# A change to a kernel

A Trainium2 kernel in Tile. Each change is traced through the code before it is run; then its result is given, and at the end why.

## The inputs

From the reference program:

~~~python
kernel_name = 'mk_gnn_resnorm_d1_gnn_r8_98109c'
_drawn_inputs = setup_inputs
def setup_inputs(seed: int=0):
    np.random.seed(seed)
    _w = jnp.asarray
    def _rec_inputs():
        import jax
        import jax.numpy as jnp
        _gk = jax.random.key(seed)
        x = -8.776e-05 + 1 * jax.random.normal(jax.random.fold_in(_gk, 1), (12500, 128), jnp.float32)
        src = jax.random.randint(jax.random.fold_in(_gk, 2), (400000,), 0, 12500, jnp.int32)
        dst = jnp.minimum((12500 * jax.random.uniform(jax.random.fold_in(_gk, 3), (400000,)) ** 2.0).astype(jnp.int32), 99999)
        _o = jnp.argsort(dst, stable=True)
        src = src[_o]
        dst = dst[_o]
        edge_weight = jax.random.uniform(jax.random.fold_in(_gk, 12), (400000,), jnp.float32, 0.0, 12)
        return (x, src, dst, edge_weight)
    x, src, dst, edge_weight = _rec_inputs()
    def _L0_gnn_setup():
        import jax, jax.numpy as jnp
        import numpy as np
        import math
        N_ATOMS = 5000
        HIDDEN = 128
        NUM_RBF = 50
        CUTOFF = 10.0
        N_EDGES = 80000
        key = jax.random.key(seed)
        ks = jax.random.split(key, 12)
        s = lambda fan_in: 1.0 / np.sqrt(fan_in)
        inp = {'h': jax.random.normal(ks[0], (N_ATOMS, HIDDEN), dtype=jnp.float32), 'edge_index': jax.random.randint(ks[1], (2, N_EDGES), 0, N_ATOMS, dtype=jnp.int64), 'distances': jax.random.uniform(ks[2], (N_EDGES,), dtype=jnp.float32) * 12.0, 'fw1': jax.random.uniform(ks[3], (NUM_RBF, HIDDEN), jnp.float32, -s(NUM_RBF), s(NUM_RBF)), 'fb1': jnp.zeros((HIDDEN,), jnp.float32), 'fw2': jax.random.uniform(ks[4], (HIDDEN, HIDDEN), jnp.float32, -s(HIDDEN), s(HIDDEN)), 'fb2': jnp.zeros((HIDDEN,), jnp.float32), 'pw': jax.random.uniform(ks[5], (HIDDEN, HIDDEN), jnp.float32, -s(HIDDEN), s(HIDDEN)), 'pb': jnp.zeros((HIDDEN,), jnp.float32), 'mw1': jax.random.uniform(ks[6], (HIDDEN, HIDDEN), jnp.float32, -s(HIDDEN), s(HIDDEN)), 'mb1': jnp.zeros((HIDDEN,), jnp.float32), 'mw2': jax.random.uniform(ks[7], (HIDDEN, HIDDEN), jnp.float32, -s(HIDDEN), s(HIDDEN)), 'mb2': jnp.zeros((HIDDEN,), jnp.float32)}
        return inp
    _L0_gnn_all = _L0_gnn_setup()
    _L0_gnn_in = {k: v for k, v in _L0_gnn_all.items() if k in ('fw1', 'fb1', 'fw2', 'fb2', 'pw', 'pb', 'mw1', 'mb1', 'mw2', 'mb2')}
    del _L0_gnn_all
    return {'x': x, 'src': src, 'dst': dst, 'edge_weight': edge_weight, 'L0_gnn_fw1': _L0_gnn_in['fw1'], 'L0_gnn_fb1': _L0_gnn_in['fb1'], 'L0_gnn_fw2': _L0_gnn_in['fw2'], 'L0_gnn_fb2': _L0_gnn_in['fb2'], 'L0_gnn_pw': _L0_gnn_in['pw'], 'L0_gnn_pb': _L0_gnn_in['pb'], 'L0_gnn_mw1': _L0_gnn_in['mw1'], 'L0_gnn_mb1': _L0_gnn_in['mb1'], 'L0_gnn_mw2': _L0_gnn_in['mw2'], 'L0_gnn_mb2': _L0_gnn_in['mb2']}
def setup_inputs(seed=0):
    import zlib
    import numpy as np
    out = dict(_drawn_inputs(seed))
    spreads = {'L0_gnn_fb1': (0.0, 0.8),
     'L0_gnn_fb2': (0.0, 0.346),
     'L0_gnn_pb': (0.0, 0.432),
     'L0_gnn_mb1': (0.0, 0.512),
     'L0_gnn_mb2': (0.0, 0.1)}
    factors = {'edge_weight': 4.688, 'L0_gnn_fw1': 8.0, 'L0_gnn_fw2': 7.36, 'L0_gnn_pw': 3.245}
    for name, (base, spread) in spreads.items():
        noise = np.random.default_rng([zlib.crc32(name.encode()), seed]).standard_normal(out[name].shape)
        drawn = base * np.exp(spread * noise) if base else spread * noise
        out[name] = jnp.asarray(drawn.astype(out[name].dtype))
    for name, factor in factors.items():
        out[name] = (out[name] * factor).astype(out[name].dtype)
    return out
~~~

## The kernel

This version passes the check below. Parts that the changes do not touch are left out, as marked.

~~~python
import math
from contextlib import ExitStack
import concourse.bass as bass
import concourse.tile as tile
from concourse import mybir
from concourse.bass import ds
from concourse.masks import make_identity
from concourse._compat import with_exitstack
F32 = mybir.dt.float32
BF16 = mybir.dt.bfloat16
I32 = mybir.dt.int32
AF = mybir.ActivationFunctionType
OP = mybir.AluOpType
AX = mybir.AxisListType
PSUM = bass.MemoryType.PSUM
DRAM = bass.MemoryType.DRAM
P = 128
CUTOFF = 10.0
NUM_RBF = 50
KR = NUM_RBF + 1
LN_EPS = 1e-5
W = 128
QT = 4
QE = QT * P
WS = 500
SB = 14
RB = 8
ROWS = (180, 435, 500, 512, 512, 512, 474)
CAPS = (58, 124, 136, 136, 136, 136, 132)
QB = (0, 7, 26, 48, 70, 93, 115, 141)
NC_ = len(QB) - 1
WIDE_C = 4
NQ = QB[-1]
AHEAD = 3
AHEAD_X = 4
FROM_X = 8
GOT = 8
LATER = 40, 4
CLEARED = 3000
CLEAR_Q = 28
CLEAR_C = 2
PACK_US = 1.5
DONE = (0.162, 5)
NODES = 70
@with_exitstack
def kernel_body(
# ... lines 47 to 59 left out
    mb1: bass.AP,
    mw2: bass.AP,
    mb2: bass.AP,
    out: bass.AP,
):
    nc = tc.nc
    N, H = x.shape
    E = src.shape[0]
    R_MAX = max(ROWS)
    NT = -(-N // P)
    NP = 2 * NQ
    MW = 2 * (NQ * QE + QE)
    CLEAR = (0, 128 * P, 384 * P, MW)
    assert H == P == W and GOT == LATER[1] + 4 and E == P * sum(ROWS) and E % P == 0 and W <= N <= 1 << SB
    assert R_MAX < 1 << (32 - RB - SB) and MW % P == 0 and len(CAPS) == len(ROWS) == NC_
    assert all(cap <= r for cap, r in zip(CAPS, ROWS))
    width = CUTOFF / NUM_RBF * 0.5
    keep = ctx.enter_context(tc.tile_pool(name="keep", bufs=1))
    dram = ctx.enter_context(tc.tile_pool(name="dram", bufs=1, space=DRAM))
    work = ctx.enter_context(tc.tile_pool(name="work", bufs=2))
    ps = ctx.enter_context(tc.tile_pool(name="ps", bufs=2, space=PSUM))
    x_sb = {}
    def load_x(t0, name="x4", bufs=8):
        t = work.tile([P, 4, H], F32, name=name, bufs=bufs)
        node_dma(t0, t, x, False)
        x_sb[t0] = t
    def rows(t0, n=4):
        return [min(P, N - t * P) for t in range(t0, min(t0 + n, NT))]
    def alike(r):
        full = sum(1 for m in r if m == P)
        return [v for v in ((0, full, P), (full, len(r) - full, r[-1])) if v[1]]
    def node_dma(t0, sb, dr, store):
        for a, m, k in alike(rows(t0)):
            d = dr[(t0 + a) * P:(t0 + a) * P + m * k].rearrange("(t p) f -> p t f", p=k)
            s = sb[:k, a:a + m]
            nc.sync.dma_start(d, s) if store else nc.sync.dma_start(s, d)
    raw = {}
    def load_rows(c):
        raw[c] = []
        for name, ap, dt in (("r_d", edge_weight, I32), ("r_dst", dst, I32), ("r_src", src, I32)):
            t = work.tile([P, R_MAX], dt, name=name, bufs=2)[:, :ROWS[c]]
            v = ap[P * sum(ROWS[:c]):P * sum(ROWS[:c + 1])].rearrange("(r l) -> r l", r=P)
            nc.sync.dma_start(t, v if ap is not edge_weight else v.bitcast(I32))
            raw[c].append(t)
    order = ctx.enter_context(tc.manual_schedule())
    ident = keep.tile([P, P], F32, name="ident")
    make_identity(nc, ident)
    iota_i = keep.tile([P, WS], I32, name="iota_i")
    nc.gpsimd.iota(iota_i, pattern=[[1, WS]], base=0, channel_multiplier=0)
    part_i = keep.tile([P, 1], I32, name="part_i")
    nc.gpsimd.iota(part_i, pattern=[[0, 1]], base=0, channel_multiplier=1)
    zero_i = keep.tile([P, 376], I32, name="zero_i")
    nc.gpsimd.memset(zero_i, 0)
    packed = dram.tile([3, MW], I32, name="packed")
    def clear_packed(k, eng):
        a, b = CLEAR[k:k + 2]
        for i in range(3):
            v = packed[i, a:b].rearrange("(p w) -> p w", p=P)
            for w0 in range(0, (b - a) // P, 376):
                n = min(376, (b - a) // P - w0)
                eng.dma_start(v[:, w0:w0 + n], zero_i[:, :n])
    clear_packed(0, nc.gpsimd)
    aggT = keep.tile([P, N], F32, name="aggT")
    to_clear = [(n0, min(n0 + WS, N)) for n0 in range(0, N, WS)]
    def clear(pieces=1, to=N):
        while pieces and to_clear and to_clear[0][0] < to:
            a, b = to_clear.pop(0)
            nc.scalar.activation(aggT[:, a:b], iota_n[:, :b - a], AF.Copy, scale=0.0)
            pieces -= 1
    def row(ap):
        return ap.rearrange("(o f) -> o f", o=1)
    def load(name, shape, ap, eng=nc.sync):
        t = keep.tile(shape, F32, name=name)
        eng.dma_start(t, ap)
        return t
    def load_bias(name, ap, eng=nc.sync):
        return load(name + "_f", [96, H], row(ap).to_broadcast([96, H]), eng)
# ... lines 137 to 139 left out
    for t0 in range(0, 4 * AHEAD_X, 4):
        load_x(t0)
    w1_sb = keep.tile([P, H], F32, name="w1_sb")
    fb2_f, mb1_f, mb2_f = (keep.tile([96, H], F32, name=k) for k in ("fb2_f", "mb1_f", "mb2_f"))
    fw2_sb, mw1_sb, mw2_sb = (keep.tile([H, H], F32, name=k)
# ... lines 145 to 150 left out
    half_pi = keep.tile([P, 1], F32, name="half_pi")
    nc.vector.memset(half_pi, math.pi / 2)
    warm = keep.tile([P, 1], F32, name="warm")
    nc.scalar.copy(warm, half_pi)
    ones = keep.tile([P, P], F32, name="ones")
    nc.vector.memset(ones, 1.0)
    ones_b = keep.tile([96, QE], BF16, name="ones_b")
    nc.vector.memset(ones_b, 1.0)
    bias_b = {}
    for name in ("pb", "fb2", "mb1", "mb2"):
        bias_b[name] = keep.tile([96, 4, H], BF16, name=name + "_b")
        nc.vector.memset(bias_b[name], 0.0)
    took = keep.tile([P, NC_], F32, name="took")
    nc.vector.memset(took, 0.0)
    low = keep.tile([P, NC_], F32, name="low")
    nc.vector.memset(low, 0.0)
    iota_n = keep.tile([P, WS], F32, name="iota_n")
    nc.vector.tensor_copy(iota_n, iota_i)
    part_f = keep.tile([P, 1], F32, name="part_f")
    nc.vector.tensor_copy(part_f, part_i)
    even = keep.tile([64, 64], F32, name="even")
    nc.vector.tensor_copy(even.rearrange("p (m t) -> p m t", t=2),
                          ident[:64, 0:64:2][:, :, None].to_broadcast([64, 32, 2]))
    before = keep.tile([P, P], F32, name="before")
    nc.vector.tensor_scalar(before, iota_n[:, :P], part_f, None, op0=OP.is_gt)
    third, side, end = (keep.tile([P, 1], F32, name=k) for k in ("third", "side", "end"))
    def sides():
        nc.vector.tensor_scalar(third, part_f, -1.0, 1.0 / 3, op0=OP.add, op1=OP.mult)
        for v in (1.5, -1.5):
            nc.vector.tensor_scalar(third, third, v * (1 << 23), None, op0=OP.add)
        nc.vector.scalar_tensor_tensor(side, third, -3.0, part_f, op0=OP.mult, op1=OP.add)
        nc.vector.tensor_scalar(side, side, float(MW), None, op0=OP.mult)
        nc.vector.tensor_scalar(end, part_f, 2.0, float(2 * NQ * QE), op0=OP.mult, op1=OP.add)
    k_f, rbf_scale, rbf_bias = (keep.tile([P, 1], F32, name=k)
                                for k in ("k_f", "rbf_scale", "rbf_bias"))
    def centers():
        nc.vector.tensor_scalar(k_f, part_f, 64.0, -64.0, op0=OP.is_ge, op1=OP.mult)
        nc.vector.tensor_add(k_f, k_f, part_f)
        nc.vector.tensor_scalar(rbf_scale, k_f, float(NUM_RBF), None, op0=OP.is_lt)
        nc.vector.tensor_scalar(rbf_bias, k_f, -CUTOFF / (NUM_RBF - 1), rbf_scale,
                                op0=OP.mult, op1=OP.mult)
    def part_of(name, t, k, less=True):
        p = keep.tile([96, H], BF16, name=f"{name}_p{k}")
        nc.scalar.copy(p, t)
        nc.scalar.copy(bias_b[name][32 * k:32 * k + 1],
                       p[32 * k:32 * k + 1, None, :].to_broadcast([1, 4, H]))
        if k < 2 and less:
            nc.vector.tensor_sub(t, t, p)
        return lambda: nc.vector.tensor_sub(t, t, p)
    def rows_times(to, lT, w, bias_b, r):
        for a, c, m in alike(r):
            nc.tensor.matmul(to[:m, a:a + c, :], ones_b[:, :m], bias_b[:, :c, :], start=True,
                             stop=False)
            for k in range(a, a + c):
                nc.tensor.matmul(to[:m, k, :], lT[:, k * P:k * P + m], w, start=False,
                                 stop=(k == a + c - 1))
    srci = keep.tile([P, NP, 2], I32, name="srci")
    cut = keep.tile([P, NP, 2], F32, name="cut")
    dl = keep.tile([P, NP, 2], F32, name="dl")
    base_i = keep.tile([1, NP], I32, name="base_i")
    cnt = keep.tile([P, NC_], F32, name="cnt")
    span = keep.tile([P, NC_], F32, name="span")
    run = keep.tile([P, 1], F32, name="run")
    bad_i = keep.tile([1, 1], I32, name="bad_i")
    late_f = keep.tile([P, NC_], F32, name="late_f")
    nc.vector.memset(late_f, 0.0)
    lim = keep.tile([64, NC_], F32, name="lim")
    def limits():
        for c in range(NC_):
            nc.vector.tensor_scalar(lim[:, c:c + 1], part_f[:64], float(2 * QB[c] - DONE[1]), 0.0,
                                    op0=OP.add, op1=OP.max)
        nc.vector.scalar_tensor_tensor(lim, lim, DONE[0], lim, op0=OP.mult, op1=OP.mult)
    def done_to(p):
        return int(DONE[0] * max(p - DONE[1], 0) ** 2) - 1
    proj = dram.tile([N, H], F32, name="proj")
    near_d = dram.tile([NP, 2 * P], F32, name="near_d")
    def bank():
        return ps.tile([P, 512], F32, name="bank", bufs=4)
    def twice_silu(ph, s, t):
        nc.scalar.activation(t, ph, AF.Tanh, scale=0.5)
        nc.vector.scalar_tensor_tensor(s, t, 1.0, ph, op0=OP.add, op1=OP.mult)
    def fold(to, d, tmp, tmp_i):
        nc.vector.tensor_scalar(tmp_i, d, 1.0 / (2 * CUTOFF), None, op0=OP.mult)
        nc.vector.scalar_tensor_tensor(to, tmp_i, -2 * CUTOFF, d, op0=OP.mult, op1=OP.add)
        nc.vector.scalar_tensor_tensor(to, to, -1.0, to, op0=OP.mult, op1=OP.max)
        nc.vector.tensor_scalar(tmp, to, -1.0, 2 * CUTOFF, op0=OP.mult, op1=OP.add)
        nc.vector.tensor_tensor(to, to, tmp, OP.min)
    def cosine(to):
        nc.scalar.activation(to, to, AF.Sin, bias=half_pi[:to.shape[0]], scale=-math.pi / CUTOFF)
    LB = RB + SB
    def one(n):
        return 0.14 + 0.00112 * n
    def two_a_cycle(n):
        return 0.13 + 0.0006 * n
    clock = [4.2]
    pool = [0.0]
    there_at = {}
    summed = {}
    awake = [0.0] * NC_
    known = [0]
    fetched = [0]
    most = [FROM_X]
    times = [0]
    def fetches(until, most):
        while fetched[0] < min(most, known[0]) and pool[0] <= until:
            q = fetched[0]
            fetch(q, table=x if q < FROM_X else None)
            pool[0] = max(pool[0], summed.get(q - (GOT if q < sum(LATER) else LATER[1]), 0.0)) + 5.15
            there_at[q] = pool[0] + 2.2
            fetched[0] += 1
    def pack(c):
        if 1 < c < NC_ - 1:
            load_rows(c + 1)
        R, CAP = ROWS[c], CAPS[c]
        bits = (R - 1).bit_length()
        def rowed(dt, name, n=R, bufs=1):
            return work.tile([P, max(n, R_MAX) if n == R else max(CAPS)], dt, name=name,
                             bufs=bufs)[:, :n]
        r_d, r_dst, r_src = raw[c]
        dma = nc.gpsimd if c == 0 else nc.sync
        first = work.tile([P, 1], F32, name="first")
        nc.vector.tensor_copy(first, r_dst[:, 0:1])
# ... lines 273 to 278 left out
        nc.vector.tensor_scalar(cnt[:, c:c + 1], gone[:, R - 1:R], -1.0, float(R),
                                op0=OP.mult, op1=OP.add)
        step = rowed(I32, "step")
        nc.vector.scalar_tensor_tensor(step, drop, 0.0, gone, op0=OP.is_equal, op1=OP.mult)
        yield one(R) + 0.1
        at = bank()
        nc.tensor.matmul(at[:, 0:1], before, cnt[:, c:c + 1], start=True, stop=(c == 0))
        if c:
            nc.tensor.matmul(at[:, 0:1], ones, run, start=False, stop=True)
            nc.vector.tensor_add(run, run, cnt[:, c:c + 1])
        else:
            nc.vector.tensor_copy(run, cnt[:, 0:1])
        rel = rowed(I32, "rel")
# ... lines 292 to 295 left out
        yield two_a_cycle(R)
        nc.vector.tensor_reduce(span[:, c:c + 1], relc, AX.X, OP.max, apply_absolute_value=True)
        yield one(R)
        nodes = rowed(I32, "nodes", bufs=2)
        nc.vector.scalar_tensor_tensor(nodes, rel, SB, r_src, op0=OP.logical_shift_left,
                                       op1=OP.bitwise_or)
        yield one(R)
        nc.vector.scalar_tensor_tensor(nodes, step, LB, nodes, op0=OP.logical_shift_left,
                                       op1=OP.bitwise_or)
        yield one(R)
        for b in range(bits):
            if b == 2:
                at_f = work.tile([P, 1], F32, name="at_f")
                nc.vector.tensor_scalar(at_f, at[:, 0:1], 2.0, end, op0=OP.mult, op1=OP.min)
                at_i = work.tile([P, 1], I32, name="at_i")
                nc.vector.tensor_add(at_i, at_f, side)
                yield 0.4
            k = 1 << b
            n = min(R - k, CAP + sum(1 << j for j in range(b + 1, bits)))
            go = rowed(I32, "go")
            nc.vector.tensor_scalar(go[:, :n + k], nodes[:, :n + k], 31 - LB - b, 31,
# ... lines 317 to 319 left out
            if b < bits - 1:
# ... lines 321 to 326 left out
                nodes = after
            else:
                nc.vector.copy_predicated(nodes[:, :n], m, nodes[:, k:n + k])
            yield one(n)
            nc.vector.copy_predicated(r_d[:, :n], m, r_d[:, k:n + k])
            yield one(n)
        front = nodes[:, :CAP]
        to = rowed(I32, "to", CAP)
        nc.vector.tensor_scalar(to, front, SB, (1 << RB) - 1, op0=OP.logical_shift_right,
                                op1=OP.bitwise_and)
        nc.vector.tensor_scalar(to, to, first, None, op0=OP.add)
# ... lines 338 to 346 left out
        line = work.tile([P, max(CAPS), 2], I32, name="line", bufs=2)[:, :CAP]
# ... lines 348 to 357 left out
        awake[c] = pool[0] + (3.5 if c == 0 else 4.0)
# ... lines 359 to 365 left out
        p0, np_ = 2 * QB[c], 2 * (QB[c + 1] - QB[c])
        pair = work.tile([64, 3, 512], I32, name="pair", bufs=1)
        dma.dma_start(pair[:np_], packed[:, p0 * 512:(p0 + np_) * 512]
                          .rearrange("s (p w) -> p s w", w=512))
        awake[c] = max(awake[c], clock[0]) + 3.5
        yield 0
        def paired(dt, name):
            return work.tile([64, 256], dt, name=name, bufs=1)[:np_]
        length = paired(I32, "length")
        nc.vector.tensor_tensor(pair[:np_, 0], pair[:np_, 0], pair[:np_, 1], OP.bitwise_or)
        nc.vector.tensor_tensor(length, pair[:np_, 0, 1::2], pair[:np_, 2, 1::2], OP.bitwise_or)
        dma.dma_start(near_d[p0:p0 + np_], length.bitcast(F32))
        stored.add(c)
        two = paired(I32, "two")
        nc.vector.tensor_tensor(two, pair[:np_, 0, ::2], pair[:np_, 2, ::2], OP.bitwise_or)
        part = paired(I32, "part")
        nc.vector.tensor_scalar(part, two, SB, (1 << SB) - 1, op0=OP.logical_shift_right,
                                op1=OP.bitwise_and)
        f_src = paired(F32, "f_src")
        if c == NC_ - 1:
            spread = paired(F32, "f_cut")
            nc.vector.scalar_tensor_tensor(spread, two, float(1 << 2 * SB), iota_n[:np_, :256],
                                           op0=OP.is_lt, op1=OP.mult)
            nc.vector.tensor_add(f_src, part, spread)
            nc.vector.tensor_scalar(f_src, f_src, float(N - 1), None, op0=OP.min)
        else:
            nc.vector.tensor_scalar(f_src, part, float(N - 1), None, op0=OP.min)
        yield 2.2
        tp = bank().rearrange("p (f j e) -> p f j e", f=4, j=2)
        def later():
            if c > 1:
                awake[c] = clock[0] + 3.0
            return 0.0 if c > 1 else 0.5
        def to_places(k, f, to):
            for j in range(2):
                nc.tensor.transpose(tp[:, k, j, :np_], f[:, j * P:(j + 1) * P], ident[:np_, :np_])
            yield later()
            nc.vector.tensor_copy(to[:, p0:p0 + np_, :].rearrange("p r j -> p j r"),
                                  tp[:, k, :, :np_])
        yield from to_places(0, f_src, srci)
        clock[0] += 1.2
        if c == 0:
            pool[0] = clock[0] + 0.4
            awake[0] = math.inf
        known[0] = QB[c + 1]
        yield 0
        part = paired(I32, "part")
        nc.vector.tensor_scalar(part, two, (1 << SB) - 1, None, op0=OP.bitwise_and)
        base = work.tile([64, 1], F32, name="base")[:np_]
        nc.vector.tensor_scalar(base, part[:, 0:1], float((CLEARED if c <= CLEAR_C else N) - W),
                                None, op0=OP.min)
        yield 0.6
        if c < WIDE_C:
            nc.tensor.matmul(tp[:np_, 3, 1, 0:1], even[:np_, :np_], base, start=True, stop=True)
            yield later()
            base = work.tile([64, 1], F32, name="base")[:np_]
            nc.vector.tensor_copy(base, tp[:np_, 3, 1, 0:1])
            yield 0.7
        f_dl = paired(F32, "f_dl")
        nc.vector.tensor_scalar(f_dl, part, base, None, op0=OP.subtract)
        yield from to_places(1, f_dl, dl)
        nc.tensor.matmul(tp[0:1, 3, 0, :np_], base, ident[:np_, :np_], start=True, stop=True)
        yield later()
        nc.vector.tensor_copy(base_i[:, p0:p0 + np_], tp[0:1, 3, 0, :np_])
        yield 2.2
        mark = paired(F32, "mark")
        nc.vector.tensor_scalar(mark, two, float(1 << 2 * SB), -1.0, op0=OP.is_ge, op1=OP.mult)
        nc.vector.scalar_tensor_tensor(late_f[:np_, c:c + 1], base, lim[:np_, c:c + 1],
                                       mark[:, 0:1], op0=OP.is_lt, op1=OP.mult)
        f_cut = paired(F32, "f_cut")
        nc.vector.tensor_scalar(f_cut, length.bitcast(F32), -2 * CUTOFF, 2 * CUTOFF,
                                op0=OP.max, op1=OP.min)
        nc.scalar.activation(f_cut, f_cut, AF.Sin, scale=math.pi / (2 * CUTOFF))
        nc.scalar.activation(f_cut, f_cut, AF.Square)
        nc.vector.tensor_reduce(low[:np_, c:c + 1], length.bitcast(F32), AX.X, OP.min)
        yield 1.0
        inside = paired(F32, "inside")
        nc.vector.scalar_tensor_tensor(inside, f_dl, 0.0, mark, op0=OP.is_ge, op1=OP.mult)
        yield 0.42
        nc.vector.scalar_tensor_tensor(inside, f_dl, float(W), inside, op0=OP.is_lt, op1=OP.mult,
                                       accum_out=took[:np_, c:c + 1])
        yield 0.42
        nc.vector.scalar_tensor_tensor(f_cut, f_cut, -1.0, mark, op0=OP.add, op1=OP.mult)
        yield from to_places(2, f_cut, cut)
        yield 1.3
    xT_of = {}
    def turn(t0, x4=None):
        r = [P] * 4 if x4 is not None else rows(t0)
        n = sum(r)
        xp = bank()
        if x4 is None:
            x4 = x_sb.pop(t0)
        for k, m in enumerate(r):
            nc.tensor.transpose(xp[:, k * P:k * P + m], x4[:m, k, :], ident[:m, :m])
        xT = work.tile([P, 4 * P], F32, name="xT", bufs=3)
        nc.scalar.copy(xT[:, :n], xp[:, :n])
        xT_of[t0] = xT
    def project(t0):
        r = rows(t0)
        h = bank().rearrange("p (k f) -> p k f", k=4)
        rows_times(h, xT_of.pop(t0), pw_sb, bias_b["pb"], r)
        hp = work.tile([P, 4, H], F32, name="hp", bufs=3)
        for a, c, m in alike(r):
            nc.scalar.copy(hp[:m, a:a + c], h[:m, a:a + c])
        node_dma(t0, hp, proj, True)
    def multiply(q):
        turn("got", got_of[q])
        h = bank().rearrange("p (k f) -> p k f", k=4)
        rows_times(h, xT_of.pop("got"), pw_sb, bias_b["pb"], [P] * 4)
        nc.scalar.copy(got_of[q], h)
    d_of, rbf_of, ph_of, t_of, s_of, pu_of, got_of, pa_of, hot_of = ({} for _ in range(9))
    quad_sb = [keep.tile([P, QT, H], F32, name=f"quad{k}") for k in range(GOT)]
    def own(q, name, also):
        k = q % (4 if q >= LATER[0] + GOT else 2)
        if k > 1:
            return quad_sb[LATER[1] + 2 * also + k - 2]
        if (name, k) not in own_sb:
            own_sb[name, k] = keep.tile([P, QT, H], F32, name=f"{name}{k}")
        return own_sb[name, k]
    own_sb = {}
    def fetch(q, idx=None, table=None):
        q_at = q if q >= 0 else NQ
        got = quad_sb[q % (GOT if q_at < LATER[0] else LATER[1])]
        for j in range(QT):
            i = srci[:, 2 * q + j // 2, j % 2:j % 2 + 1] if idx is None else idx[:, j:j + 1]
            nc.gpsimd.indirect_dma_start(
                out=got[:, j, :], out_offset=None, in_=proj if table is None else table,
                in_offset=bass.IndirectOffsetOnAxis(ap=i, axis=0))
        got_of[q] = got
    def quads(o):
        return [q for q in (2 * o, 2 * o + 1) if q < NQ]
    def radial(o, lengths, eng=None):
        d = work.tile([P, QE], F32, name="d", bufs=3)
        for h, ap in enumerate(lengths):
            (eng or nc.sync).dma_start(d[h * 64:h * 64 + 64], ap.to_broadcast([64, QE]))
        d_of[o] = d, len(lengths)
    next_o = [0]
    def radials(to):
        while next_o[0] < min(to, -(-NQ // 2)):
            o = next_o[0]
            if not all(chunk_of(q) in stored for q in quads(o)):
                break
            radial(o, [near_d[2 * q:2 * q + 2].rearrange("(o p) e -> o (p e)", o=1)
                       for q in quads(o)])
            next_o[0] += 1
    def chunk_of(q):
        return max(c for c in range(NC_) if QB[c] <= q)
    def basis(o):
        d, n = d_of.pop(o)
        u = n * 64
        rbf = work.tile([P, QE], F32, name="rbf")
        nc.scalar.activation(rbf[:u], d[:u], AF.Square, bias=rbf_bias[:u], scale=rbf_scale[:u])
        nc.scalar.activation(rbf[:u], rbf[:u], AF.Exp, scale=-1.0 / (2.0 * width * width))
        rbf_of[o] = rbf, n
    def first(o):
        rbf, n = rbf_of.pop(o)
        ph = ps.tile([P, 2, QE], F32, name="ph", bufs=1)
        for h in range(n):
            p0 = h * 64
            nc.tensor.matmul(ph[:, h, :], w1_sb[p0:p0 + KR], rbf[p0:p0 + KR], start=True, stop=True)
        ph_of[o] = ph, n
    def tanh(o):
        ph, n = ph_of[o]
        t = work.tile([P, 2, QE], F32, name="t", bufs=1)
        nc.scalar.activation(t[:, :n], ph[:, :n], AF.Tanh, scale=0.5)
        t_of[o] = t
    def silu(o):
        ph, n = ph_of.pop(o)
        s = work.tile([P, 2, QE], F32, name="s")
        nc.vector.scalar_tensor_tensor(s[:, :n], t_of.pop(o)[:, :n], 1.0, ph[:, :n],
                                       op0=OP.add, op1=OP.mult)
        for h in range(n):
            s_of[2 * o + h] = s[:, h]
    def second(q):
        s = s_of.pop(q)
        pu = bank()
        nc.tensor.matmul(pu, ones_b[:, :P], bias_b["fb2"].rearrange("k j f -> k (j f)"), start=True,
                         stop=False)
        for j in range(QT):
            nc.tensor.matmul(pu[:, j * H:(j + 1) * H], s[:, j * P:(j + 1) * P], fw2_h,
                             start=False, stop=(j == QT - 1))
        pu_of[q] = pu
    def message(q):
        msg = own(q, "msg", 0)
        nc.vector.tensor_mul(msg, pu_of.pop(q).rearrange("p (j f) -> p j f", j=QT), got_of.pop(q))
        return msg
    def place(q):
        hot = own(q, "hot", 1)
        for j in range(QT):
            at = 2 * q + j // 2, slice(j % 2, j % 2 + 1)
            nc.vector.tensor_scalar(hot[:, j, :], iota_n[:, :W], dl[:, at[0], at[1]],
                                    cut[:, at[0], at[1]], op0=OP.is_equal, op1=OP.mult)
        hot_of[q] = hot
    def windows(q):
        return 1 if chunk_of(q) < WIDE_C else 2
    def sum_up(q, msg):
        hot = hot_of.pop(q)
        if q % 2 == 0:
            pa_of["two"] = ps.tile([P, 2, 2 * W], F32, name="sums", bufs=2)
        pa = pa_of[q] = pa_of["two"][:, q % 2, :]
        n = QT // windows(q)
        for j in range(QT):
            k = j // n
            nc.tensor.matmul(pa[:, k * W:(k + 1) * W], msg[:, j, :], hot[:, j, :],
                             start=(j % n == 0), stop=(j % n == n - 1))
    bases = {}
    def base_of(q, ks=(0, 1)):
        for k in ks:
            if k == windows(q):
                break
            _, v = nc.values_load_multi_w_load_instructions(
                base_i[0:1, 2 * q + k:2 * q + k + 1], engines=[mybir.EngineType.DVE],
                min_val=0, max_val=N - W,
                skip_runtime_bounds_check_because="bases are destinations, and at most N - W")
            bases[q, k] = v[0]
    def added(q):
        return max((q - 2) // 2 * 2 if q < NQ - 4 else q - 1, 0)
    def add(q):
        pa = pa_of.pop(q)
        for k in range(windows(q)):
            to = aggT[:, ds(bases.pop((q, k)), W)]
            nc.vector.tensor_add(to, to, pa[:, k * W:(k + 1) * W])
    late = {}
    z_of, zs_of, py_of, st_of = {}, {}, {}, {}
    def node_first(t0):
        n = sum(rows(t0))
        pz = bank()
        nc.tensor.matmul(pz[:, :n], bias_b["mb1"][:, 0, :], ones_b[:, :n], start=True, stop=False)
        nc.tensor.matmul(pz[:, :n], mw1_sb, aggT[:, t0 * P:t0 * P + n], start=False, stop=True)
        t = work.tile([P, QE], F32, name="zt", tag="xT", bufs=3)
        nc.scalar.activation(t[:, :n], pz[:, :n], AF.Tanh, scale=0.5)
        z_of[t0] = pz, t
    def node_silu(t0):
        n = sum(rows(t0))
        pz, t = z_of.pop(t0)
        s = work.tile([P, QE], F32, name="zs", tag="hp", bufs=3)
        nc.vector.scalar_tensor_tensor(s[:, :n], t[:, :n], 1.0, pz[:, :n], op0=OP.add, op1=OP.mult)
        zs_of[t0] = s
    def node_second(t0):
        py_of[t0] = bank().rearrange("p (k f) -> p k f", k=4)
        rows_times(py_of[t0], zs_of.pop(t0), late["mw2"], bias_b["mb2"], rows(t0))
    def node_stats(t0, st):
        r = rows(t0)
        y, py = x_sb[t0], py_of.pop(t0)
        for a, c, m in alike(r):
            nc.vector.scalar_tensor_tensor(y[:m, a:a + c], y[:m, a:a + c], 2.0, py[:m, a:a + c],
                                           op0=OP.mult, op1=OP.add)
        for k, m in enumerate(r):
            nc.vector.bn_stats(st[:m, k, :], y[:m, k, :])
    def scales(st, n):
        def tmp(name, dt=F32):
            return work.tile([P, 16], dt, name=name, bufs=1)[:, :n]
        def sts(o, a, v, b, op0, op1):
            nc.vector.scalar_tensor_tensor(o, a, v, b, op0=op0, op1=op1)
        mean, dif, v = tmp("mean"), tmp("dif"), tmp("v")
        nc.vector.tensor_add(mean, st[:, :n, 1], st[:, :n, 4])
        nc.vector.tensor_sub(dif, st[:, :n, 1], st[:, :n, 4])
        sts(dif, dif, 0.25, dif, OP.mult, OP.mult)
        nc.vector.tensor_add(v, st[:, :n, 2], st[:, :n, 5])
        sts(v, v, 1.0 / H, dif, OP.mult, OP.add)
        nc.vector.tensor_scalar(v, v, LN_EPS, None, op0=OP.add)
        g_i, g, w = tmp("g_i", I32), tmp("g"), tmp("w")
        nc.vector.tensor_scalar(g_i, v.bitcast(I32), 1, None, op0=OP.logical_shift_right)
        nc.vector.tensor_scalar(g_i, g_i, -1.0, float(0x5f3759df), op0=OP.mult, op1=OP.add)
        r, by = (work.tile([P, 16], F32, name=k, bufs=2)[:, :n] for k in ("rs", "by"))
        a = g_i.bitcast(F32)
        for k in range(3):
            nc.vector.tensor_mul(g, a, a)
            sts(w, g, -0.5, v, OP.mult, OP.mult)
            sts(r, w, 1.5, a, OP.add, OP.mult)
            a = r
        sts(by, mean, -0.5, r, OP.mult, OP.mult)
        return r, by
    def normalize(t0, rs, by, both=False):
        y = x_sb.pop(t0)
        for k, m in enumerate(rows(t0)):
            if both and k:
                nc.vector.tensor_scalar(y[:m, k, :], y[:m, k, :], rs[:m, k:k + 1], by[:m, k:k + 1],
                                        op0=OP.mult, op1=OP.add)
            else:
                nc.scalar.activation(y[:m, k, :], y[:m, k, :], AF.Identity, bias=by[:m, k:k + 1],
                                     scale=rs[:m, k:k + 1])
        node_dma(t0, y, out, True)
    ready = []
    def scaled(group, st):
        rs, by = scales(st, sum(len(rows(t)) for t in group))
        ready.extend((t, rs[:, t - group[0]:], by[:, t - group[0]:]) for t in group)
    def statistics():
        st = work.tile([P, 16, 6], F32, name="st")
        nc.vector.memset(st, 0.0)
        return st
    def finish(these, have=()):
        every = list(have) + these
        for t0 in every[:4]:
            if t0 not in x_sb:
                load_x(t0)
        for k, t0 in enumerate(every):
            if k + 4 < len(every) and every[k + 4] not in x_sb:
                load_x(every[k + 4])
            if k % 4 == 0:
                st = statistics()
            for t1 in every[len(have) if k == 0 else k + 2:k + 3]:
                if t1 not in have:
                    node_first(t1)
            if k == 0 and not have:
                node_silu(t0)
            node_second(t0)
# ... lines 673 to 675 left out
            if k % 4 == 3 or k + 1 == len(every):
                scaled(every[k // 4 * 4:k + 1], st)
            if ready and k + 1 < len(every):
                normalize(*ready.pop(0))
        while ready:
            normalize(*ready.pop(0), both=True)
    begin, at_q = {}, NODES
    for t0 in range(0, NT, 4):
        while done_to(2 * added(at_q)) < min((t0 + 4) * P, N) and at_q < NQ:
            at_q += 1
        if at_q + 2 > NQ:
            break
        begin[t0] = at_q
        at_q += 3
    last = [t0 for t0 in begin if begin[t0] + 3 >= NQ]
    early = [t0 for t0 in begin if t0 not in last]
    def nodes(q):
        if ready:
            normalize(*ready.pop(0))
        for k, t0 in enumerate(early + last):
            if begin[t0] - 8 == q:
                load_x(t0)
            if begin[t0] + 3 == q and t0 in early:
                if k % 4 == 0:
                    st_of[0] = statistics()
                node_stats(t0, st_of[0][:, k % 4 * 4:])
                if k % 4 == 3 or k + 1 == len(early):
                    scaled(early[k // 4 * 4:k + 1], st_of[0])
            if begin[t0] + 2 == q and t0 in early:
                node_second(t0)
            if begin[t0] == q:
                node_first(t0)
            if begin[t0] + 1 == q:
                node_silu(t0)
        if q == NQ - 4:
            for t0 in range(0, NT, 4):
                if t0 not in begin:
                    load_x(t0)
    st_of = {}
    def count():
        miss = keep.tile([P, 5], F32, name="miss")
# ... lines 717 to 722 left out
        nc.vector.tensor_scalar(miss[:, 2:3], miss[:, 2:3], 0.0, None, op0=OP.is_lt)
        nc.vector.tensor_reduce(miss[:, 3:4], low, AX.X, OP.min)
        nc.vector.tensor_scalar(miss[:, 3:4], miss[:, 3:4], -2 * CUTOFF, None, op0=OP.is_lt)
        cp = bank()
        nc.tensor.matmul(cp[:1, :4], ones[:, 0:1], miss[:, :4], start=True, stop=True)
        nc.vector.tensor_reduce(miss[0:1, 4:5], cp[:1, :4], AX.X, OP.add)
        nc.vector.tensor_copy(bad_i, miss[0:1, 4:5])
    stored = set()
    chunks = [pack(c) for c in range(NC_)]
    todo = list(range(NC_))
    tiles = list(range(0, NT, 4))
    def go_on(c):
        v = next(chunks[c], None)
        if v is None:
            todo.remove(c)
        else:
            clock[0] += v
    def pack_until(us, among=2):
        while clock[0] < us and todo and todo[0] < among:
            have = [c for c in todo[:2] if c < among]
            c = next((c for c in have if awake[c] <= clock[0]), None)
            if c is None:
                clock[0] = min([us] + [awake[c] for c in have])
            else:
                go_on(c)
    def multiplies(until):
        while times[0] < min(FROM_X, fetched[0]) and there_at[times[0]] <= until:
            multiply(times[0])
            times[0] += 1
    go_on(0)
    part_of("pb", pb_f, 0)
    go_on(0)
# ... lines 755 to 764 left out
    for k, t0 in enumerate(tiles):
# ... lines 766 to 795 left out
    fw2_h = keep.tile([H, H], F32, name="fw2_h")
# ... lines 797 to 807 left out
    for q in range(NQ):
        while todo and todo[0] <= chunk_of(min(q + 3, NQ - 1)):
            go_on(todo[0])
        nodes(q)
        most[0] = min(NQ, max(min(q + GOT, sum(LATER)), q + LATER[1]))
        fetches(clock[0], most[0])
        fetches(math.inf, min(NQ, q + AHEAD + 1))
        assert fetched[0] > min(NQ - 1, q + AHEAD)
        multiplies(max(clock[0], there_at[min(q + 1, NQ - 1)]))
        if q >= CLEAR_Q:
            clear()
        if loads_later and q >= 8:
            nc.sync.dma_start(*loads_later.pop(0))
        radials(q // 2 + 5)
        if q % 2 and q + 3 < NQ:
            tanh((q + 3) // 2)
        if q % 2 == 0 and 0 < q < NQ - 4:
            first(q // 2 + 2)
        if q % 2 and q + 5 < NQ:
            basis((q + 5) // 2)
        if q + 2 < NQ:
            second(q + 2)
        msg = message(q)
        sum_up(q, msg)
        now = range(added(q), added(q + 1))
        for k in now:
            base_of(k, (0,))
        if q + 1 < NQ:
            place(q + 1)
        for k in now:
            base_of(k, (1,))
            add(k)
        if q % 2 and q + 3 < NQ:
            silu((q + 3) // 2)
        clock[0] = max(clock[0], there_at[q])
        summed[q] = clock[0] + 0.7
        clock[0] += (3.1 if q % 2 else 1.9) + 0.3 * (windows(q) - 1)
        if q == 1:
            clear_packed(2, nc.sync)
        if q + 1 < NQ:
            pack_until(max(there_at[q + 1], clock[0] + PACK_US), NC_)
        if NODES - 8 <= q < NODES - 2:
            part_of(*(("mb1", mb1_f) if q < NODES - 5 else ("mb2", mb2_f)), (q - NODES + 8) % 3)
        elif q == NODES - 2:
            late["mw2"] = mw2_h = keep.tile([H, H], F32, name="mw2_h")
# ... lines 853 to 862 left out
    with tc.If(total > 0):
        nc.vector.memset(aggT, 0.0)
        def again(e0, seen):
            def column(ap, dt, name):
                t = work.tile([P, QT], dt, name=name, bufs=1)
                nc.sync.dma_start(t, ap[ds(e0, QE)].rearrange("(j p) -> p j", p=P))
                return t
            idx = column(src, I32, "idx")
            loc_i = column(dst, I32, "loc_i")
            lengths = column(edge_weight, F32, "lengths")
            loc = work.tile([P, QT], F32, name="loc", bufs=1)
            nc.vector.tensor_copy(loc, loc_i)
            wgt = work.tile([P, QT], F32, name="wgt", bufs=1)
            near = work.tile([P, QT], F32, name="near", bufs=1)
            nc.vector.tensor_scalar(near, lengths, CUTOFF, 0.5, op0=OP.is_le, op1=OP.mult)
            if seen:
                nc.vector.memset(near[:, :seen], 0.0)
            fold(wgt, lengths, work.tile([P, QT], F32, name="fold_f", bufs=1),
                 work.tile([P, QT], I32, name="fold_i", bufs=1))
            cosine(wgt)
            nc.vector.scalar_tensor_tensor(wgt, wgt, 1.0, near, op0=OP.add, op1=OP.mult)
            fetch(-2, idx)
            radial(-1, [edge_weight[ds(e0, QE)].rearrange("(o e) -> o e", o=1)])
            basis(-1)
            first(-1)
            tanh(-1)
            silu(-1)
            second(-2)
            u = own(0, "msg", 0)
            for j in range(QT):
                nc.vector.tensor_scalar(u[:, j, :], pu_of[-2][:, j * H:(j + 1) * H],
                                        wgt[:, j:j + 1], None, op0=OP.mult)
            msg = own(1, "msg", 0)
            nc.vector.tensor_mul(msg, u, got_of.pop(-2))
            for n0 in range(0, N, WS):
                n = min(WS, N - n0)
                at = work.tile([P, QT], F32, name="at")
                nc.vector.tensor_scalar(at, loc, float(-n0), None, op0=OP.add)
                pa = bank()
                for j in range(QT):
                    hot = work.tile([P, WS], F32, name="hot_all", tag="d", bufs=3)
                    nc.vector.tensor_scalar(hot[:, :n], iota_n[:, :n], at[:, j:j + 1],
                                            None, op0=OP.is_equal)
                    nc.tensor.matmul(pa[:, :n], msg[:, j, :], hot[:, :n],
                                     start=(j == 0), stop=(j == QT - 1))
                nc.vector.tensor_add(aggT[:, n0:n0 + n], aggT[:, n0:n0 + n], pa[:, :n])
        with tc.For_i(0, E // QE, 1) as g:
            again(g * QE, 0)
        if E % QE:
            again(E - QE, QT - E % QE // P)
        finish(tiles)
_INS = ["x", "src", "dst", "edge_weight", "L0_gnn_fw1", "L0_gnn_fb1", "L0_gnn_fw2", "L0_gnn_fb2",
        "L0_gnn_pw", "L0_gnn_pb", "L0_gnn_mw1", "L0_gnn_mb1", "L0_gnn_mw2", "L0_gnn_mb2"]
def kernel(**inputs):
    import numpy as _np
    import concourse.bacc as _bacc
    import concourse.tile as _tile
    from concourse import mybir as _mybir
    from concourse.bass_utils import run_bass_kernel_spmd as _run
    nc = _bacc.Bacc("TRN2", target_bir_lowering=False, num_devices=1)
    arrays, args = {}, []
    for name in _INS:
        a = _np.ascontiguousarray(inputs[name])
        arrays[f"in_{name}_dram"] = a
        args.append(nc.dram_tensor(f"in_{name}_dram", a.shape, _mybir.dt.from_np(a.dtype), kind="ExternalInput").ap())
    shape = tuple(_np.shape(inputs["x"]))
    args.append(nc.dram_tensor("out_0_dram", shape, _mybir.dt.float32, kind="ExternalOutput").ap())
# ... lines 930 to 934 left out
~~~

## The check

Each version is built for the chip and then run in the instruction-level simulator with its race detector on. The run must end, and the outputs must be finite and agree with the reference within bounds. A version can fail by a data race, a semaphore race, a deadlock, NaN or inf, wrong values, a read of memory that it has not written, or a refusal by the build. The simulator fills memory that was never written with NaN and refuses most reads of bytes that still belong to an earlier tile. Tile gives a tile its slot at its first write; tiles of one tag take their slots in the order in which the code first writes them, while other ready work may be reordered; a deadlock over slots is found when the kernel is built. The race detector takes semaphore waits and drains, with what follows from them, as order. Queue order serves between TensorE's matmuls and transposes, except in the row-tile case below; on another engine it does not order a compute instruction's write after an earlier compute instruction's read, whatever the distance. It also counts as data races, when nothing orders them, two engines on one PSUM bank and 32-partition quadrant, reads included; two matmuls from different row tiles of one tiling mode into one bank and quadrant; and two Pool instructions in which different Q7 cores both read or both write the same 16 partitions, the cores being counted from each operand's start partition. A wait on an engine's compute instruction covers its earlier compute instructions. Most reads of SBUF or PSUM bytes last written under another tensor's name are refused, padding included.

## Change 1, to the kernel above

~~~diff
--- before.py
+++ after.py
@@ -35,7 +35,7 @@
 AHEAD_X = 4
 FROM_X = 8
 GOT = 8
-LATER = 40, 4
+LATER = 24, 4
 CLEARED = 3000
 CLEAR_Q = 28
 CLEAR_C = 2
@@ -70,7 +70,7 @@
     NP = 2 * NQ
     MW = 2 * (NQ * QE + QE)
     CLEAR = (0, 128 * P, 384 * P, MW)
-    assert H == P == W and GOT == LATER[1] + 4 and E == P * sum(ROWS) and E % P == 0 and W <= N <= 1 << SB
+    assert H == P == W and GOT == LATER[1] + 4 and LATER[0] % GOT == 0 and E == P * sum(ROWS) and E % P == 0 and W <= N <= 1 << SB
     assert R_MAX < 1 << (32 - RB - SB) and MW % P == 0 and len(CAPS) == len(ROWS) == NC_
     assert all(cap <= r for cap, r in zip(CAPS, ROWS))
     width = CUTOFF / NUM_RBF * 0.5
@@ -224,8 +224,12 @@
         return int(DONE[0] * max(p - DONE[1], 0) ** 2) - 1
     proj = dram.tile([N, H], F32, name="proj")
     near_d = dram.tile([NP, 2 * P], F32, name="near_d")
+    free = [ps.tile([P, 512], F32, name=f"bank{k}", bufs=1) for k in range(4)]
+    held = []
     def bank():
-        return ps.tile([P, 512], F32, name="bank", bufs=4)
+        while not free:
+            go_on(held[0])
+        return free.pop(0)
     def twice_silu(ph, s, t):
         nc.scalar.activation(t, ph, AF.Tanh, scale=0.5)
         nc.vector.scalar_tensor_tensor(s, t, 1.0, ph, op0=OP.add, op1=OP.mult)
@@ -282,6 +286,7 @@
         nc.vector.scalar_tensor_tensor(step, drop, 0.0, gone, op0=OP.is_equal, op1=OP.mult)
         yield one(R) + 0.1
         at = bank()
+        held.append(c)
         nc.tensor.matmul(at[:, 0:1], before, cnt[:, c:c + 1], start=True, stop=(c == 0))
         if c:
             nc.tensor.matmul(at[:, 0:1], ones, run, start=False, stop=True)
@@ -307,6 +312,8 @@
             if b == 2:
                 at_f = work.tile([P, 1], F32, name="at_f")
                 nc.vector.tensor_scalar(at_f, at[:, 0:1], 2.0, end, op0=OP.mult, op1=OP.min)
+                held.remove(c)
+                free.append(at)
                 at_i = work.tile([P, 1], I32, name="at_i")
                 nc.vector.tensor_add(at_i, at_f, side)
                 yield 0.4
@@ -391,18 +398,26 @@
         else:
             nc.vector.tensor_scalar(f_src, part, float(N - 1), None, op0=OP.min)
         yield 2.2
-        tp = bank().rearrange("p (f j e) -> p f j e", f=4, j=2)
+        def turned():
+            t = bank()
+            held.append(c)
+            return t, t.rearrange("p (j e) -> p j e", j=2)
+        def back(t):
+            held.remove(c)
+            free.append(t)
         def later():
             if c > 1:
-                awake[c] = clock[0] + 3.0
+                awake[c] = clock[0] + 5.0
             return 0.0 if c > 1 else 0.5
-        def to_places(k, f, to):
+        def to_places(f, to):
+            t, tp = turned()
             for j in range(2):
-                nc.tensor.transpose(tp[:, k, j, :np_], f[:, j * P:(j + 1) * P], ident[:np_, :np_])
+                nc.tensor.transpose(tp[:, j, :np_], f[:, j * P:(j + 1) * P], ident[:np_, :np_])
             yield later()
             nc.vector.tensor_copy(to[:, p0:p0 + np_, :].rearrange("p r j -> p j r"),
-                                  tp[:, k, :, :np_])
-        yield from to_places(0, f_src, srci)
+                                  tp[:, :, :np_])
+            back(t)
+        yield from to_places(f_src, srci)
         clock[0] += 1.2
         if c == 0:
             pool[0] = clock[0] + 0.4
@@ -416,17 +431,21 @@
                                 None, op0=OP.min)
         yield 0.6
         if c < WIDE_C:
-            nc.tensor.matmul(tp[:np_, 3, 1, 0:1], even[:np_, :np_], base, start=True, stop=True)
+            t, tp = turned()
+            nc.tensor.matmul(tp[:np_, 0, 0:1], even[:np_, :np_], base, start=True, stop=True)
             yield later()
             base = work.tile([64, 1], F32, name="base")[:np_]
-            nc.vector.tensor_copy(base, tp[:np_, 3, 1, 0:1])
+            nc.vector.tensor_copy(base, tp[:np_, 0, 0:1])
+            back(t)
             yield 0.7
         f_dl = paired(F32, "f_dl")
         nc.vector.tensor_scalar(f_dl, part, base, None, op0=OP.subtract)
-        yield from to_places(1, f_dl, dl)
-        nc.tensor.matmul(tp[0:1, 3, 0, :np_], base, ident[:np_, :np_], start=True, stop=True)
+        yield from to_places(f_dl, dl)
+        t, tp = turned()
+        nc.tensor.matmul(tp[0:1, 0, :np_], base, ident[:np_, :np_], start=True, stop=True)
         yield later()
-        nc.vector.tensor_copy(base_i[:, p0:p0 + np_], tp[0:1, 3, 0, :np_])
+        nc.vector.tensor_copy(base_i[:, p0:p0 + np_], tp[0:1, 0, :np_])
+        back(t)
         yield 2.2
         mark = paired(F32, "mark")
         nc.vector.tensor_scalar(mark, two, float(1 << 2 * SB), -1.0, op0=OP.is_ge, op1=OP.mult)
@@ -446,7 +465,7 @@
                                        accum_out=took[:np_, c:c + 1])
         yield 0.42
         nc.vector.scalar_tensor_tensor(f_cut, f_cut, -1.0, mark, op0=OP.add, op1=OP.mult)
-        yield from to_places(2, f_cut, cut)
+        yield from to_places(f_cut, cut)
         yield 1.3
     xT_of = {}
     def turn(t0, x4=None):
@@ -459,20 +478,25 @@
             nc.tensor.transpose(xp[:, k * P:k * P + m], x4[:m, k, :], ident[:m, :m])
         xT = work.tile([P, 4 * P], F32, name="xT", bufs=3)
         nc.scalar.copy(xT[:, :n], xp[:, :n])
+        free.append(xp)
         xT_of[t0] = xT
     def project(t0):
         r = rows(t0)
-        h = bank().rearrange("p (k f) -> p k f", k=4)
+        b = bank()
+        h = b.rearrange("p (k f) -> p k f", k=4)
         rows_times(h, xT_of.pop(t0), pw_sb, bias_b["pb"], r)
         hp = work.tile([P, 4, H], F32, name="hp", bufs=3)
         for a, c, m in alike(r):
             nc.scalar.copy(hp[:m, a:a + c], h[:m, a:a + c])
+        free.append(b)
         node_dma(t0, hp, proj, True)
     def multiply(q):
         turn("got", got_of[q])
-        h = bank().rearrange("p (k f) -> p k f", k=4)
+        b = bank()
+        h = b.rearrange("p (k f) -> p k f", k=4)
         rows_times(h, xT_of.pop("got"), pw_sb, bias_b["pb"], [P] * 4)
         nc.scalar.copy(got_of[q], h)
+        free.append(b)
     d_of, rbf_of, ph_of, t_of, s_of, pu_of, got_of, pa_of, hot_of = ({} for _ in range(9))
     quad_sb = [keep.tile([P, QT, H], F32, name=f"quad{k}") for k in range(GOT)]
     def own(q, name, also):
@@ -547,7 +571,9 @@
         pu_of[q] = pu
     def message(q):
         msg = own(q, "msg", 0)
-        nc.vector.tensor_mul(msg, pu_of.pop(q).rearrange("p (j f) -> p j f", j=QT), got_of.pop(q))
+        pu = pu_of.pop(q)
+        nc.vector.tensor_mul(msg, pu.rearrange("p (j f) -> p j f", j=QT), got_of.pop(q))
+        free.append(pu)
         return msg
     def place(q):
         hot = own(q, "hot", 1)
@@ -600,16 +626,19 @@
         pz, t = z_of.pop(t0)
         s = work.tile([P, QE], F32, name="zs", tag="hp", bufs=3)
         nc.vector.scalar_tensor_tensor(s[:, :n], t[:, :n], 1.0, pz[:, :n], op0=OP.add, op1=OP.mult)
+        free.append(pz)
         zs_of[t0] = s
     def node_second(t0):
-        py_of[t0] = bank().rearrange("p (k f) -> p k f", k=4)
-        rows_times(py_of[t0], zs_of.pop(t0), late["mw2"], bias_b["mb2"], rows(t0))
+        py_of[t0] = bank()
+        rows_times(py_of[t0].rearrange("p (k f) -> p k f", k=4), zs_of.pop(t0), late["mw2"], bias_b["mb2"], rows(t0))
     def node_stats(t0, st):
         r = rows(t0)
-        y, py = x_sb[t0], py_of.pop(t0)
+        y, b = x_sb[t0], py_of.pop(t0)
+        py = b.rearrange("p (k f) -> p k f", k=4)
         for a, c, m in alike(r):
             nc.vector.scalar_tensor_tensor(y[:m, a:a + c], y[:m, a:a + c], 2.0, py[:m, a:a + c],
                                            op0=OP.mult, op1=OP.add)
+        free.append(b)
         for k, m in enumerate(r):
             nc.vector.bn_stats(st[:m, k, :], y[:m, k, :])
     def scales(st, n):
@@ -685,27 +714,27 @@
             at_q += 1
         if at_q + 2 > NQ:
             break
-        begin[t0] = at_q
+        begin[t0] = [at_q + k for k in ((0, 2, 3, 5) if NODES + 24 < at_q < NQ - 20 else (0, 1, 2, 3))]
         at_q += 3
-    last = [t0 for t0 in begin if begin[t0] + 3 >= NQ]
+    last = [t0 for t0 in begin if begin[t0][3] >= NQ]
     early = [t0 for t0 in begin if t0 not in last]
     def nodes(q):
         if ready:
             normalize(*ready.pop(0))
         for k, t0 in enumerate(early + last):
-            if begin[t0] - 8 == q:
+            if begin[t0][0] - 5 == q:
                 load_x(t0)
-            if begin[t0] + 3 == q and t0 in early:
+            if begin[t0][3] == q and t0 in early:
                 if k % 4 == 0:
                     st_of[0] = statistics()
                 node_stats(t0, st_of[0][:, k % 4 * 4:])
                 if k % 4 == 3 or k + 1 == len(early):
                     scaled(early[k // 4 * 4:k + 1], st_of[0])
-            if begin[t0] + 2 == q and t0 in early:
+            if begin[t0][2] == q and t0 in early:
                 node_second(t0)
-            if begin[t0] == q:
+            if begin[t0][0] == q:
                 node_first(t0)
-            if begin[t0] + 1 == q:
+            if begin[t0][1] == q:
                 node_silu(t0)
         if q == NQ - 4:
             for t0 in range(0, NT, 4):
@@ -726,6 +755,7 @@
         cp = bank()
         nc.tensor.matmul(cp[:1, :4], ones[:, 0:1], miss[:, :4], start=True, stop=True)
         nc.vector.tensor_reduce(miss[0:1, 4:5], cp[:1, :4], AX.X, OP.add)
+        free.append(cp)
         nc.vector.tensor_copy(bad_i, miss[0:1, 4:5])
     stored = set()
     chunks = [pack(c) for c in range(NC_)]
@@ -825,9 +855,9 @@
             first(q // 2 + 2)
         if q % 2 and q + 5 < NQ:
             basis((q + 5) // 2)
+        msg = message(q)
         if q + 2 < NQ:
             second(q + 2)
-        msg = message(q)
         sum_up(q, msg)
         now = range(added(q), added(q + 1))
         for k in now:
@@ -892,6 +922,7 @@
             for j in range(QT):
                 nc.vector.tensor_scalar(u[:, j, :], pu_of[-2][:, j * H:(j + 1) * H],
                                         wgt[:, j:j + 1], None, op0=OP.mult)
+            free.append(pu_of.pop(-2))
             msg = own(1, "msg", 0)
             nc.vector.tensor_mul(msg, u, got_of.pop(-2))
             for n0 in range(0, N, WS):
@@ -906,6 +937,7 @@
                     nc.tensor.matmul(pa[:, :n], msg[:, j, :], hot[:, :n],
                                      start=(j == 0), stop=(j == QT - 1))
                 nc.vector.tensor_add(aggT[:, n0:n0 + n], aggT[:, n0:n0 + n], pa[:, :n])
+                free.append(pa)
         with tc.For_i(0, E // QE, 1) as g:
             again(g * QE, 0)
         if E % QE:
~~~

### Trace

1. The diff, in order.
- `LATER = 24, 4`, with an added assert: from which quad the gather uses `quad_sb[0..3]`, and from which `own` uses `quad_sb[4..7]`.
- `bank()`: four named PSUM tiles with bufs=1 and a Python list `free`. When it is empty, `go_on(held[0])` runs.
- `pack`: `at` is returned at `b == 2`. The one `tp` becomes one bank per use (`turned`, `back`). The sleep in `later` is 5.0.
- `turn`, `project`, `multiply`, `message`, `node_silu`, `node_stats`, `count`, `again`: each returns its bank.
- `begin` holds four trips, and (0, 2, 3, 5) applies for 94 < at_q < 121. `load_x` is at begin − 5.
- `message(q)` comes before `second(q + 2)`.

2. PSUM space. Four tiles [P, 512] F32 are 4 × 2 KiB. `ph` is [P, 2, 512] F32, 4 KiB, one buffer. `sums` is [P, 2, 256] F32, 2 KiB, two buffers. That is 4 + 2 + 2 = 8 banks, which the Trainium skill's PSUM page gives as the whole.

3. Gather buffers. Does quad 24 overwrite a quad still wanted? `most` is max(min(q+8, 24), q+4), so quad 24 is first allowed at q=21. It goes to `quad_sb[0]`, whose last holder was quad 16, read by `message(16)`. Quad 27 at q=24 takes `quad_sb[3]` from quad 19. Quad 28 at q=25 takes slot 0 from quad 24, read in trip 24. The forced fetch of q+3 replaces q−1. Each reader is already in the program, so Tile records the write after read.

4. `own` uses upper quads from q=32: `place(34)` in trip 33 writes `quad_sb[6]`, `message(34)` writes `quad_sb[4]`. Their last gathered contents, quads 20 to 23, ended at trip 23. Indices are 4 to 7, in range. In `again`, `fetch(-2)` takes −2 % 4 = 2, while own(0) and own(1) use `own_sb`. No overlap.

5. Is a bank handed out while still needed? `turn` appends `xp` after the copy to `xT`. `project` appends after its last copy, `multiply` after the copy to `got_of[q]`, `message` after the `tensor_mul`, `node_silu` after reading `pz`, and `node_stats` after the loop reading `py` (`bn_stats` reads `y`). `again` returns `pu` after the four reads and `pa` after the add, so the loop body is balanced. `at` goes back after `at_f` is computed, and no printed line reads it later. The next writer is a TensorE instruction on the same tile, so Tile orders it behind the recorded read.

6. Contents. `t.rearrange("p (j e) -> p j e", j=2)` gives e=256, and np_ is at most 52. The transposes write all 128 partitions by np_ columns, exactly what the copy reads. The `even` matmul writes [np_, 1] and the base matmul writes [1, np_]; each is read back over the same range. Each user opens with `start=True`, and a bank has one user at a time, so one user does not clear the bits of another's open group.

7. Can `go_on(held[0])` re-enter a running generator? A chunk holds at most one bank: `at` is returned before the first `turned()`, and each `back` precedes the next `turned`. A chunk inside `bank()` is therefore not in `held`, even when calls nest. R=180 has 8 bits, so `b == 2` is always reached.

8. Can `held` be empty when `free` is empty? At the start of a trip two `pu` are out. `message(q)` now returns one before `second(q + 2)` takes one. `multiply` needs one at a time, and it runs only for the first eight quads. With (0, 1, 2, 3), `pz` lives a to a+1 and `py` a+2 to a+3. The next tile starts at a+3 or later and comes after `node_stats` in the loop, so nodes hold one bank: three in all, and one is left for a pack.

9. With (0, 2, 3, 5), `py` of tile t is out from a+3 to a+5, and `pz` of the next tile over the same trips. Then 2 + 2 = 4 banks are out after trips a+3 and a+4. A pack asking there would index an empty list. Is any pack alive after q=94? A 512-row chunk yields about 21.4 us in its bit loop (sum of n is 3977), and roughly 38 us in all. Chunks 2 to 6 need about 188 us. Gathers advance 5.15 us a quad, and a trip charges about 2.5 us, so about 2.6 us is left to packing per trip. That is near 72 trips, plus some idling while both chunks sleep, so the end is past q=70, likely before 95. Partly unseen yields make this an estimate.

10. Change back at at_q ≥ 121: `py` of t and `pz` of t+1 coexist only at a+3. At a+5, t returns `py` before t+1 takes its own. Tiles in `last` return `pz` at `begin[t0][1]`, at most 140, below NQ=141.

11. The longer sleep: could chunk c+1 write `length` (bufs=1) while chunk c still needs its own? That would be a slot cycle. Chunk c+1 starts only when c first sleeps. The sleeps of c total about 32 us, of which roughly half is packing time, about 17 us. Chunk c+1 needs about 28 us of work plus 4.0 and 3.5 us of sleep before `length`. It arrives later; the margin is moderate. The forced `go_on(held[0])` stops once `free` holds a bank again.

12. `x4` has 8 slots. Tile t+8 loads at a+19 or later. The group of t is scaled by a+14, and t is normalized at a+15, t+1 at a+16, while t+9 loads at a+22. Larger gaps delay both alike. `zt` is written at a and read at a+2, and its tag has three slots. `node_first` keeps its trip, so `done_to` still covers it.

13. `finish`: without `have`, three `pz` at first, one returned by `node_silu`, then one `py`: three out, then similar, within four. Its lines 673 to 675, part of `count`, the lines before the main loop and the end of `kernel` are left out; unseen bank use there cannot be judged.

14. Weighing: no certain fault in the printed lines. The riskiest new access is a pack's `bank()` while nodes hold two banks; the bound `NODES + 24 < at_q` closes it, by the estimate in step 9. Next is the slot overlap of step 11. The forecast is a pass.

Verdict before the run: it passes the check (chance of passing: 80 in 100).

### Result

The version passed the check.

## Why change 1 passed

A near version deadlocked:

~~~text
DeadlockException: Deadlock detected!
Tile x4_8021 (needed by I-8022, InstDMACopy from kernel.py::95) is waiting for a slot of tag 'x4' (without tag= or offset=, a tile's tag is its name) of pool 'work' (bufs=8); all of that tag's slots are held by x4_6844, x4_6977, x4_7125, x4_7344, x4_7499, x4_7653, x4_8017, x4_8019.
If the tiles on a line above must be live at the same time, raise bufs= for their tag or give some of them another tag.
  line 930, in kernel: with _tile.TileContext(nc) as tc:
~~~

From that version to this one (the hunks that bear on the fault; 16 others are left out):

~~~diff
--- before.py
+++ after.py
@@ -686,5 +715,5 @@
         if at_q + 2 > NQ:
             break
-        begin[t0] = [at_q + k for k in ((0, 2, 3, 5) if at_q + 5 < NQ - 3 else (0, 1, 2, 3))]
+        begin[t0] = [at_q + k for k in ((0, 2, 3, 5) if NODES + 24 < at_q < NQ - 20 else (0, 1, 2, 3))]
         at_q += 3
     last = [t0 for t0 in begin if begin[t0][3] >= NQ]
~~~

The easiest place to break was the eight slots of tag `x4` at trip 137, where `if q == NQ - 4` loads every tile not in `begin`. By the printed `done_to` and `added`, `begin` starts 22 tiles; the last six start at trips 122, 125, 128, 132, 135 and 138. Three remain for trip 137.

Here `(0, 2, 3, 5) if NODES + 24 < at_q < NQ - 20` leaves those six on `(0, 1, 2, 3)`. The group 122, 125, 128, 132 gets its last statistics at 135, so `normalize(*ready.pop(0))` retires two tiles, at 136 and 137, before the loads. Four live tiles plus three make seven.

The near version's condition, `at_q + 5 < NQ - 3`, still spread the start at 132, moving its statistics, and the group's scaling, to 137. The first normalize then came at 138, after the loads: six plus three is nine. The message agrees: six older holders, then `x4_8017` and `x4_8019`, with `x4_8021` waiting. Likely the cycle closes because `normalize` ends in a store on `nc.sync`, written behind the waiting load.

The limit of eight and the deadlock come from the code and the message; the trip numbers are counted from the code.

On a chip. No chip run of this version is shown, and a pass in the simulator leaves that open.

The trace in hindsight. The forecast held, but the deciding place was passed over: step 12 looked at `x4` without the loads at `NQ - 4`.

Step 12, "Tile t+8 loads at a+19 or later", is false: the tile started at 122 has its t+8 loaded at 137, a+15. It is normalized at 136, so one trip separates them. Also in step 12, "scaled by a+14" is false for the group 106, 110, 114, 118: 123, a+17.

Step 10, "coexist only at a+3", is false at the change back: the tile of 118 has `py` out when the tile of 122 takes `pz`, at a+4.

Step 3 misreads `most`: `sum(LATER)` is 28, not 24, so quad 24 is first allowed at q=17 and quad 27 at q=20. Their slots' last holders, quads 16 and 19, are read one trip earlier, so its conclusion stands.

Step 9's "over the same trips" is false for the tiles of 106, 110 and 114: their next tile starts at a+4, so four banks are out only after a+4.

Step 9's 3977 recounts correctly. Its end of packing and step 11's margin rest on estimates, step 13 partly on left-out lines. The pass settles that no bank request or slot cycle failed in this build.

To carry over. When a pipeline's stage offsets are stretched, count the live tiles of each tag at every place that loads it, the one-off batch near the end included, using the actual start trips rather than a uniform spacing.
